# A change to a kernel

A Trainium2 kernel in raw Bass for eight cores. Each change is traced through the code before it is run; then its result is given, and at the end why.

## The inputs

From the reference program:

~~~python
kernel_name = 'mk_prb_d1_jaxref_r4_0fa56d'
~~~

The reference program's inputs, by name, type and shape, before any split over the cores:

~~~text
L0_attn_hidden_states: float32 [1, 2048, 512]
L0_attn_Wq: float32 [512, 512]
L0_attn_Wk: float32 [512, 512]
L0_attn_Wv: float32 [512, 512]
L0_attn_Wo: float32 [512, 512]
L0_attn_Wg1: float32 [16, 512]
L0_attn_Wg2: float32 [512, 16]
L0_attn_o_norm_weight: float32 [16]
L0_ffn_A: float32 [8, 64, 512]
L0_ffn_B: float32 [8, 512, 64]
L0_ffn_Wr: float32 [8, 512]
L0_ffn_br: float32 [8]
~~~

## The kernel

This version passes the check below. Parts that the changes do not touch are left out, as marked.

~~~python
from contextlib import ExitStack
import numpy as np
import concourse.bass as bass
from concourse import mybir
CORES = 8
P = 128
S = 2048
D = 512
NH = 32
HD = 16
HH = HD // 2
CH = 64
NCH = S // CH
# ... lines 14 to 16 left out
KT = D // P
ST = S // P
BW = 512
NB = S // BW
NQ = S // CORES
QT = NQ // P
VW = HD + 1
# ... lines 24 to 33 left out
HIT = 2.0e38
# ... lines 35 to 42 left out
Q_AT = {"C": 0, "D": CH, "B": 2 * CH, "A": 3 * CH}
KEYS = {"A": (192, 512), "B": (128, 1024), "C": (64, 1536), "D": (0, 2048)}
RUN0 = [("B", i) for i in range(2)] + [("C", i) for i in range(3)]
RUN1 = [("A", 0)] + [("D", i) for i in range(4)]
NP_ = len(RUN0)
assert all(KEYS[q][1] == BW * sum(1 for r in RUN0 + RUN1 if r[0] == q) for q in "ABCD")
# ... lines 49 to 63 left out
for _g, _banks in enumerate(GROUPS):
    for _b, _tiles in enumerate(_banks):
        _at = _b * BW
# ... lines 67 to 69 left out
        assert _at <= (_b + 1) * BW and (_at == (_b + 1) * BW or _b == len(_banks) - 1)
# ... lines 71 to 79 left out
UNITS = [(1, g, n) for n in range(NB - 1) for g in range(2)] + [(1, 0, NB - 1), (0, 0, 0), (1, 1, NB - 1), (0, 1, 0)]
# ... lines 81 to 92 left out
def unit_width(u):
    return BW if UNITS[u][0] else NQ
# ... lines 95 to 128 left out
def build(nc, x, xt, xq, wqkv, wlr, wg2, wo, wa, wb, onorm, br, rope, ropeq, krows, cbias, fut, perm, identf, identb, tri,
# ... lines 130 to 133 left out
    xr = x.rearrange("(n p) d -> p n d", p=P)
    xqr = xq.rearrange("(n p) d -> p n d", p=P)
    outr = out.rearrange("(n p) d -> p n d", p=P)
    with ExitStack() as ctx:
        def sb(name, shape, dt):
            return ctx.enter_context(nc.sbuf_tensor(name, shape, dt))
        def sem(name):
            return ctx.enter_context(nc.semaphore(name))
        ps = ctx.enter_context(nc.psum_tensor("ps", [P, 8, BW], F32))
        ARENA = 15750
        arena = sb("arena", [P, ARENA], F32)
        place = {"A": 0, "B": 0}
        def carve(stage, words):
            at = place[stage]
            place[stage] = at + words
            assert place[stage] <= ARENA, (stage, place)
            return arena[:, at:at + words]
        xh = sb("xh", [P, 2, KT, BW], F32R)
        xl = sb("xl", [P, 2, KT, BW], F32R)
        wh = sb("wh", [P, 2, KT, D], F32R)
        wl = sb("wl", [P, 2, KT, D], F32R)
        xnq = sb("xnq", [P, KT, NQ], F32)
        idf = sb("idf", [P, P], F32)
        idb = sb("idb", [P, P], BF16)
        tri_sb = sb("tri_sb", [P, CH], BF16)
        own_sb = sb("own_sb", [P, 2, P], BF16)
        cbias_sb = sb("cbias_sb", [P, QT, NCH], F32)
        fut_sb = sb("fut_sb", [P, QT, NCH], BF16)
        pick_sb = sb("pick_sb", [P, QT, NP_], F32)
        lr = sb("lr", [P, NQ], F32)
        vall = sb("vall", [P, NH * ST * VW], F32)
        v4 = vall[:].rearrange("p (h t w) -> p h t w", h=NH, t=ST)
        kstack = sb("kstack", [P, RING, S], BF16)
        qstack = sb("qstack", [P, NH, NQ], BF16)
        mstack = sb("mstack", [P, NH, NCH], BF16)
        maskq = sb("maskq", [P, NH, QT, NCH], BF16)
# ... lines 170 to 175 stand in the diff
        wa_sb = wq_sb
        rot = carve("A", 8 * BW).rearrange("p (s k c) -> p s k c", s=4, k=2)
        cs = carve("A", 4 * BW).rearrange("p (s k c) -> p s k c", s=2, k=2)
        csq = carve("A", 2 * NQ).rearrange("p (k c) -> p k c", k=2)
        parts = carve("A", 4 * NPART * BW).bitcast(BF16).rearrange("p (s k a c) -> p s k a c", s=4, k=2, a=NPART)
        wlr_sb = carve("A", KT * 24).rearrange("p (k n) -> p k n", k=KT)
        stats = carve("A", 4 * 6).rearrange("p (t k) -> p t k", t=4)
        mv = carve("A", 4 * 2).rearrange("p (t k) -> p t k", t=4)
        rstd = carve("A", NB * 4).rearrange("p (n t) -> p n t", n=NB)
        LP = NE + 7
        lg = carve("A", QT * LP).rearrange("p (t e) -> p t e", t=QT)
        lghit = carve("A", QT * LP).rearrange("p (t e) -> p t e", t=QT)
        lmax8 = carve("A", QT * 8).rearrange("p (t e) -> p t e", t=QT)
        lexp = carve("A", QT * NE).rearrange("p (t e) -> p t e", t=QT)
        lsum = carve("A", QT)
        br_sb = carve("A", NE)
        wg2_sb = carve("A", D)
        ew = sb("ew", [P, QT, NE], F32)
        ksum = sb("ksum", [P, 4, NCH], F32)
        kmT = cs[:, 0].rearrange("p k c -> p (k c)")[:, 0:4 * P]
        kmean = sb("kmean", [P, 4, NCH], F32)
        kmp = sb("kmp", [P, 4, NPART, NCH], BF16)
        perm_sb = sb("perm_sb", [P, NCH], F32)
        PROBS = 3
        prob = carve("B", PROBS * 2 * BW).rearrange("p (s c) -> p s c", s=PROBS)
        stage = carve("B", 2 * HB * NQ).rearrange("p (s c) -> p s c", s=2 * HB)
        sq_first = carve("B", KT * NQ)
        hw = sq_first.rearrange("p (t n) -> p t n", t=QT)
        assert place["B"] == KT * D + 4 * 2 * BW
        sig = carve("B", KT * NQ).rearrange("p (k c) -> p k c", k=KT)
        merged = carve("B", 2 * NQ).rearrange("p (s c) -> p s c", s=2)
        GW = NCH + TOPK
        gate = carve("B", HB * QT * GW).rearrange("p (h t c) -> p h t c", h=HB, t=QT)
        ghit = carve("B", HB * QT * GW).rearrange("p (h t c) -> p h t c", h=HB, t=QT)
        top8 = carve("B", HB * QT * 8).rearrange("p (h t c) -> p h t c", h=HB, t=QT)
        mxp = carve("B", 2 * NP_).rearrange("p (s k) -> p s k", s=2)
        mxs = carve("B", QT * NP_).rearrange("p (t k) -> p t k", t=QT)
        sel_sb = carve("B", 2 * 32).rearrange("p (s k) -> p s k", s=2)
        means_sb = carve("B", 2 * 32).rearrange("p (s k) -> p s k", s=2)
        onorm_sb = carve("B", 2)
        scratch = carve("B", 1)
        norm = carve("B", QT * NH).rearrange("p (t n) -> p t n", t=QT)
        wo_sb = carve("B", KT * D).rearrange("p (k n) -> p k n", k=KT)
        xres = carve("B", QT * D).rearrange("p (t d) -> p t d", t=QT)
        u_sb = carve("B", KT * NQ).rearrange("p (k c) -> p k c", k=KT)
        assert place["B"] >= 8704 + 2 * NPART * BW
        wb_sb = carve("B", KT * D).rearrange("p (k n) -> p k n", k=KT)
        esum = carve("B", QT * D).rearrange("p (t d) -> p t d", t=QT)
        hm = stage[:, 0:KT, :]
        late = qstack[:].rearrange("p h c -> p (h c)").bitcast(F32)
        sq_at = [sq_first[:, NQ * i:NQ * (i + 1)] for i in range(NHB // 2)] + [late[:, NQ * i:NQ * (i + 1)] for i in range(NHB // 2)]
        z = late[:, KT * NQ:2 * KT * NQ].rearrange("p (k c) -> p k c", k=KT)
        wide = late[:, 3 * KT * NQ:3 * KT * NQ + QT * D].rearrange("p (t n) -> p t n", t=QT)
        ms_sb = late[:, 2 * KT * NQ:2 * KT * NQ + NQ]
        osb = late[:, 2 * KT * NQ:2 * KT * NQ + QT * D].rearrange("p (t d) -> p t d", t=QT)
        wah, wal = xh[:, 0], xl[:, 0]
        xnh, xnl = wh[:, 0, :, 0:NQ], wl[:, 0, :, 0:NQ]
# ... lines 233 to 239 stand in the diff
        w_centred = sem("w_centred")
        spread_done = sem("spread_done")
        folded = sem("folded")
        xq_ready = sem("xq_ready")
        ld_id = sem("ld_id")
        ld_wk = [sem(f"ld_wk{i}") for i in range(KT)]
        ld_wv = sem("ld_wv")
        ld_rope = [sem(f"ld_rope{i}") for i in range(2)]
        ld_ropeq = sem("ld_ropeq")
        ld_wq = sem("ld_wq")
        ld_small = sem("ld_small")
        ld_const = sem("ld_const")
        ld_rows = sem("ld_rows")
        ld_wb = sem("ld_wb")
        ld_res = sem("ld_res")
        ld_b = sem("ld_b")
        ld_gate = sem("ld_gate")
        wh_done = sem("wh_done")
        wl_done = sem("wl_done")
        wlv_done = sem("wlv_done")
        xh_done = sem("xh_done")
        ln_step = sem("ln_step")
        ln_sqrt = sem("ln_sqrt")
        ln_inv = sem("ln_inv")
        tp_done = sem("tp_done")
        x_split = sem("x_split")
# ... lines 266 to 335 left out
            b = 2 + 2 * (i % 2)
            return ps[:, b:b + 2, :].rearrange("p b c -> p (b c)")
        PV = ps[:, 6, 0:NQ]
        MISC = ps[:, 7, :]
        MISCB = MISC.bitcast(BF16)
        block = ctx.enter_context(nc.Block())
        def lowest(ops, eng, v):
            wd = unit_width(v)
            eng.wait_ge(mid_done, v + 1)
            wait(eng, lo_done, v)
            ops.tensor_tensor(parts[:, v % 4, :, 2, 0:wd], rot[:, v % 4, :, 0:wd], parts[:, v % 4, :, 1, 0:wd],
                              ALU.subtract).then_inc(lo_done, 1)
        def residual(ops, eng, v):
            w, g, n = UNITS[v]
            wd = unit_width(v)
            eng.wait_ge(hi_done, v + 1)
            wait(eng, ks_done, sum(1 for i in UNITS[:v + 1] if i[0]))
            wait(eng, res_done, v)
            ops.tensor_tensor(rot[:, v % 4, :, 0:wd], rot[:, v % 4, :, 0:wd], parts[:, v % 4, :, 0, 0:wd],
                              ALU.subtract).then_inc(res_done, 1)
        def masked(ops, eng, bt):
            eng.wait_ge(tk_step, 3 * bt + 3)
            mq = maskq[:, HB * bt:HB * bt + HB, :, :]
            ops.tensor_scalar(mq, ghit[:, :, :, 0:NCH], HIT, MASK, ALU.is_lt, ALU.mult).then_inc(mk_step, 1)
            eng.wait_ge(mk_step, bt + 1)
            ops.tensor_tensor(mq, mq, fut_sb[:].unsqueeze(1).broadcast_to((P, HB, QT, NCH)), ALU.add).then_inc(mask_ready, 1)
# ... lines 362 to 371 stand in the diff
                sp.dma_start(raw[:, 0, k, :], wqkv[1, :, k, :]).then_inc(ld_wk[k], 16)
            for k in range(KT):
                sp.dma_start(xt_sb[:, k, :], xt[:, k, 0:BW]).then_inc(ld_xt0[k], 16)
            sp.dma_start(raw[:, 1], wqkv[2]).then_inc(ld_wv, 16)
# ... lines 376 to 381 stand in the diff
            sp.dma_start(br_sb, br.partition_broadcast(P)).then_inc(ld_small, 16)
            sp.dma_start(perm_sb[0:NCH, :], perm).then_inc(ld_small, 16)
# ... lines 384 to 390 stand in the diff
                             (fut_sb[:], fut), (pick_sb[:], pick)):
                sp.dma_start(dst, src).then_inc(ld_const, 16)
            sp.wait_ge(proj_read, first_unit(0) + 2)
            load_rope(2)
            def load_parts(dst, src, done):
                for a, (r0, r1) in enumerate(PART_ROWS):
                    n = (r1 - r0) // HD
                    sp.dma_start(dst[r0:r1], src[a].unsqueeze(1).broadcast_to((HD, n) + tuple(src.shape[2:]))).then_inc(done, 16)
            def load_stack(h):
                load_parts(kstack[:, h % RING, :], k_parts[:, h], ld_stack[h % RING])
            def store_parts(u):
                w, g, n = UNITS[u]
                sp.wait_ge(lo_done, u + 1)
                wd = unit_width(u)
                dst = (q_parts, k_parts)[w]
                for half in range(2):
                    sp.dma_start(
                        dst[:, 16 * g:16 * g + 16].rearrange("a h (d two) c -> two (h d) a c", two=2)
# ... lines 409 to 420 stand in the diff
                store_parts(u)
            def store_means(g):
                sp.wait_ge(km_step, 4 * (g + 1))
                sp.dma_start(m_parts[16 * g:16 * g + 16].rearrange("h (d two) a c -> (h d) two (a c)", two=2),
                             kmp[:, 2 * g:2 * g + 2, :, :].rearrange("p i a c -> p i (a c)")).then_inc(st_km[g], 16)
            def load_means(g):
                sp.wait_ge(st_km[g], 16)
                for a, (r0, r1) in enumerate(PART_ROWS):
                    n = (r1 - r0) // HD
                    for i in range(n):
                        sp.dma_start(mstack[r0 + i:r1:n, 16 * g:16 * g + 16, :],
                                     m_parts[16 * g:16 * g + 16, :, a, :].rearrange("h d c -> d h c")).then_inc(ld_m[g], 16)
            def load_queries(g):
                for s, n in slot_uses(0, g):
                    sp.wait_ge(st_part[s], 32 * n)
                for r0, r1 in PART_ROWS:
                    n = (r1 - r0) // HD
                    for a in range(n):
                        sp.dma_start(qstack[r0 + a:r1:n, 16 * g:16 * g + 16, :],
                                     q_parts[a, 16 * g:16 * g + 16].rearrange("h d c -> d h c")).then_inc(ld_q[g], 16)
            sp.wait_ge(proj_done, NU)
            sp.dma_start(wa_sb, wa).then_inc(ld_gate, 16)
            store_parts(6)
            store_means(0)
            store_parts(7)
            load_means(0)
            sp.wait_ge(ln_step, 3 * NB)
# ... lines 448 to 463 left out
            sp.wait_ge(x_split, NB * KT)
# ... lines 465 to 480 left out
        def _(pe):
# ... lines 482 to 493 left out
            def spread(n):
                if n == 0:
                    pe.wait_ge(ld_id, 16)
                pe.wait_ge(ln_inv, n + 1)
                wait(pe, v_read, (0, 4, 8, 8)[n])
                wait(pe, folded, n)
                for t in range(4):
                    mm = pe.matmul(ps[:, ROW_BANK, t * P:(t + 1) * P], rstd[:, n, t:t + 1].broadcast_to((P, P)), idf[:],
                                   start=True, stop=True)
                mm.then_inc(spread_done, 1)
            def turn_queries():
                pe.wait_ge(xq_ready, 1)
                for k in range(KT):
                    for t in range(QT):
                        mm = pe.transpose(ps[:, TURN_BANK + k // 2, (k % 2) * NQ + t * P:(k % 2) * NQ + (t + 1) * P],
                                          x_sb[:, t, k * P:(k + 1) * P], idf[:])
                mm.then_inc(tp_done, 1)
            def project_first(u):
                for k in range(KT):
                    pe.wait_ge(wl_done, k + 1)
                    pe.wait_ge(x_split, k + 1)
                    for half in range(2):
                        m = 2 * UNITS[u][1] + half
                        for a, b in ((wh, xh), (wl, xh), (wh, xl)):
                            mm = pe.matmul(pbank(u, half), a[:, 0, k, m * P:(m + 1) * P], b[:, 0, k, :],
                                           start=(k == 0 and a is wh and b is xh), stop=(k == KT - 1 and b is xl))
                mm.then_inc(proj_done, 1)
            def project_keys(u, half):
# ... lines 522 to 525 left out
                for k in range(KT):
                    if half == 0:
                        pe.wait_ge(wl_done, k + 1)
                        pe.wait_ge(x_split, KT * n + k + 1)
                    for a, b in ((wh, xh), (wl, xh), (wh, xl)):
                        mm = pe.matmul(pbank(u, half), a[:, 0, k, m * P:(m + 1) * P], b[:, n % 2, k, :],
                                       start=(k == 0 and a is wh and b is xh), stop=(k == KT - 1 and b is xl))
# ... lines 533 to 544 left out
            def v_tile(t):
# ... lines 546 to 553 left out
                for k in range(KT):
                    for a, b in ((xh, wh), (xh, wl), (xl, wh)):
                        mm = pe.matmul(ps[:, V_BANKS[t % len(V_BANKS)], :], a[:, n % 2, k, at:at + P], b[:, 1, k, :],
                                       start=(k == 0 and a is xh and b is wh), stop=(k == KT - 1 and a is xl))
# ... lines 558 to 613 left out
            def piece(h, n):
# ... lines 615 to 621 left out
                for quad in range(4):
                    q, r = (RUN0, RUN1)[quad // 2][n]
                    at, o = 32 * quad, S1[i % 2][32 * quad:32 * quad + 32, :]
                    key, q0 = KEYS[q][0] + BW * r, Q_AT[q] + 32 * (quad % 2)
                    mm = pe.matmul(o, qstack[0:P - 1, h, q0:q0 + 32], kstack[0:P - 1, h % RING, key:key + BW],
# ... lines 627 to 657 left out
            def turn_means(g):
                pe.wait_ge(ks_done, key_sums_before(UNITS.index((1, g, NB - 1)) + 1))
# ... lines 660 to 665 left out
                for i in range(2 * g, 2 * g + 2):
                    mm = pe.matmul(MISC[:, i * NCH:(i + 1) * NCH], kmT[0:NCH, i * P:(i + 1) * P], perm_sb[0:NCH, :],
                                   start=True, stop=True)
                mm.then_inc(misc_done, 1)
            def first_gates_ready():
                pe.wait_ge(ld_q[0], 96)
                pe.wait_ge(ld_const, 16 * 6)
            def gate_factor():
                pe.wait_ge(proj_read, NU)
                pe.wait_ge(ld_gate, 32)
                for j in range(KT):
                    pe.matmul(ps[:, 2 + j // 2, (j % 2) * NQ:(j % 2 + 1) * NQ], wg2_sb[0:HD, j * P:(j + 1) * P], lr[0:HD, :],
                              start=True, stop=True).then_inc(g_done, 1)
            keep_busy(WARM_UP)
            weight_mean(0)
            project_first(0)
            weight_mean(1)
            project_keys(1, 0)
            project_keys(1, 1)
            spread(0)
            turn_queries()
            for n in range(NB - 1):
                if n:
                    u = first_unit(n)
                    project_keys(u, 0)
                    project_keys(u, 1)
# ... lines 692 to 703 stand in the diff
            project_keys(8, 1)
            turn_means(0)
            project_queries(9)
            order_means(0)
            v_tile(8)
            turn_logits()
            v_tile(9)
            turn_means(1)
            v_tile(10)
            order_means(1)
            v_tile(11)
            gate_factor()
            v_tile(12)
            first_gates_ready()
            first_gates(0)
            v_tile(13)
            v_tile(14)
            first_gates(1)
            v_tile(15)
            def expert(t):
                if t == 0:
                    pe.wait_ge(sig_done, 2)
                    pe.wait_ge(xn_split, 1)
                for k in range(KT):
                    if t == 0:
                        pe.wait_ge(wa_split, k + 1)
# ... lines 730 to 824 left out
                    pe.wait_ge(s1_read, len(S1_USES))
                    mean_squares([0, 2, 4, 6, 1, 3, 5])
                if h == NH - 1:
                    turn_squares(0)
                if h < NH:
                    values(h, 0)
                if h + 2 < NH:
                    piece(h + 2, 4)
                if merge_after(h) is not None:
                    merge(merge_after(h))
                if h == HB - 1:
                    pe.wait_ge(ld_b, 16 * 4)
            mean_squares([NHB - 1])
            for j in range(KT - 1):
                widen(j)
            turn_squares(1)
            output(0)
            widen(KT - 1)
            for j in range(1, KT):
                output(j)
        @block.scalar
        def _(act):
            def deviations(n):
                act.wait_ge(ln_step, 3 * n + 3)
                nc.scalar.activation(rstd[:, n, :], rstd[:, n, :], ACT.Sqrt).then_inc(ln_sqrt, 1)
            def token_high(b, k):
# ... lines 851 to 860 stand in the diff
            def query_rows():
                act.wait_ge(tp_done, 1)
                turned = ps[:, TURN_BANK:TURN_BANK + 2, :].rearrange("p b (k c) -> p (b k) c", c=NQ)
                nc.scalar.copy(xnq[:, :, 0:CH], turned[:, :, CH:2 * CH])
                nc.scalar.copy(xnq[:, :, CH:2 * CH], turned[:, :, 0:CH])
                nc.scalar.copy(xnq[:, :, 2 * CH:NQ], turned[:, :, 2 * CH:NQ]).then_inc(xnq_ready, 1)
            def v_copy(t):
                if t == 0:
                    act.wait_ge(ones_set, 1)
                if t % 4 == 0:
                    act.wait_ge(ln_inv, t // 4 + 1)
                act.wait_ge(v_done, t + 1)
                nc.scalar.activation(v4[:, :, t, 0:HD], ps[:, V_BANKS[t % len(V_BANKS)], :].rearrange("p (h d) -> p h d", h=NH),
                                     ACT.Copy, scale=rstd[:, t // 4, t % 4:t % 4 + 1]).then_inc(v_read, 1)
            def high(u):
                wd = unit_width(u)
                act.wait_ge(rot_done, u + 1)
                if u >= 4:
                    act.wait_ge(st_part[u % 4], 32 * (u // 4))
                nc.scalar.copy(parts[:, u % 4, :, 0, 0:wd], rot[:, u % 4, :, 0:wd]).then_inc(hi_done, 1)
            def middle(u):
                wd = unit_width(u)
                act.wait_ge(res_done, u + 1)
                nc.scalar.copy(parts[:, u % 4, :, 1, 0:wd], rot[:, u % 4, :, 0:wd]).then_inc(mid_done, 1)
            act.wait_ge(mean_set, 1)
            nc.scalar.activation(mv[:, 0, 0:1], mean_sb[:, 0:1], ACT.Sqrt).then_inc(sqrt_loaded, 1)
            for k in range(KT):
                weight_high(k)
                token_high(0, k)
            deviations(0)
            for i in range(2):
                act.wait_ge(w_centred, KT + i + 1)
                nc.scalar.copy(wh[:, 1, 2 * i:2 * i + 2, :].rearrange("p k n -> p (k n)"),
# ... lines 894 to 936 stand in the diff
            high(9)
            middle(8)
            v_copy(9)
            middle(9)
            turned_means(1)
            act.wait_ge(ld_gate, 32)
            nc.scalar.copy(xnh, xnq[:]).then_inc(xn_high, 1)
            v_copy(10)
            v_copy(11)
            nc.scalar.copy(wah, wa_sb).then_inc(wa_high, 1)
            act.wait_ge(rt_step, 3)
            nc.scalar.activation(lexp, lexp, ACT.Exp).then_inc(rt_exp, 1)
            for i in range(2):
                act.wait_ge(g_done, 2 * i + 2)
                nc.scalar.activation(sig[:, 2 * i:2 * i + 2, :].rearrange("p k c -> p (k c)"), ps[:, 2 + i, :],
                                     ACT.Sigmoid).then_inc(sig_done, 1)
            for t in range(12, ST):
                v_copy(t)
            def first_mask_rows():
                act.wait_ge(misc_done, misc_at("masks", 0) + 1)
                nc.scalar.copy(qstack[KR:P, 0:HB, :].rearrange("p h c -> p (h c)"), MISCB[KR:P, :]).then_inc(misc_read, 1)
            def max_rows(h):
                act.wait_ge(misc_done, misc_at("max", h) + 1)
                heads = rows_of(h)
                nc.scalar.copy(qstack[KR:P, h:heads[-1] + 1:2, :],
                               MISCB[KR:P, 0:NQ * len(heads)].rearrange("p (h c) -> p h c", c=NQ)).then_inc(misc_read, 1)
            def hidden(i):
                act.wait_ge(ht_done, i + 1)
                nc.scalar.copy(hm[:, :, i * P:(i + 1) * P], ps[:, 4 + i, :].rearrange("p (k c) -> p k c", k=KT)).then_inc(hm_done, 1)
            def expert_sums(t):
                act.wait_ge(e_done, t + 1)
                nc.scalar.copy(esum[:, t, :], ps[:, 4 + t, :]).then_inc(e_read, 1)
# ... lines 969 to 982 left out
            def evacuate(h):
# ... lines 984 to 986 left out
                nc.scalar.copy(stage[:, h % (2 * HB), :], PV).then_inc(pv_read, 1)
            def merged_rows(bt):
# ... lines 989 to 991 left out
                nc.scalar.copy(merged[:, bt % 2, :], MISC[:, 0:NQ]).then_inc(misc_read, 1)
# ... lines 993 to 1007 left out
                if h < NH:
                    exponential(h, 1)
                if h + 1 < NH:
                    max_rows(h + 1)
                if h < NH:
                    exponential(h, 2)
            merged_rows(NHB - 1)
            def output_high(j):
                act.wait_ge(z_done, j + 1)
                nc.scalar.copy(zh[:, j, :], z[:, j, :]).then_inc(z_high, 1)
            act.wait_ge(ms_done, 2)
            nc.scalar.copy(ms_sb[32 * (KT - 1):P, :], ps[32 * (KT - 1):P, 1, 0:NQ]).then_inc(ms_read, 1)
            output_high(0)
            roots(1)
            output_high(1)
            output_high(2)
            output_high(3)
        @block.vector
        def _(dve):
            def centre(k):
                dve.wait_ge(w_mean, 1)
                nc.vector.tensor_tensor(raw[:, 0, k, :], raw[:, 0, k, :], ps[:, W_MEAN[0], :], ALU.subtract).then_inc(w_centred, 1)
            def centre_pair(i):
                dve.wait_ge(w_mean, 2)
                nc.vector.tensor_tensor(raw[:, 1, 2 * i:2 * i + 2, :], raw[:, 1, 2 * i:2 * i + 2, :],
                                        ps[:, W_MEAN[1], :].unsqueeze(1).broadcast_to((P, 2, D)), ALU.subtract).then_inc(w_centred, 1)
# ... lines 1034 to 1040 stand in the diff
                    cp = nc.vector.bn_aggr(mv[:, t, :], stats[:, t, :])
                cp.then_inc(ln_step, 1)
                dve.wait_ge(ln_step, 3 * n + 2)
                nc.vector.tensor_scalar(rstd[:, n, :], mv[:, :, 1], LN_EPS, None, ALU.add).then_inc(ln_step, 1)
            def inverse_deviations(n):
                dve.wait_ge(ln_sqrt, n + 1)
                nc.vector.reciprocal(rstd[:, n, :], rstd[:, n, :]).then_inc(ln_inv, 1)
            def normalise_queries():
                dve.wait_ge(ln_inv, 1)
                for t in range(QT):
                    cp = nc.vector.tensor_scalar(x_sb[:, t, :], x_sb[:, t, :], mv[:, t, 0:1], rstd[:, 0, t:t + 1],
                                                 ALU.subtract, ALU.mult)
                cp.then_inc(xq_ready, 1)
            def fold(n):
                dve.wait_ge(ld_rope[n % 2], 16 * (n // 2 + 1))
                dve.wait_ge(spread_done, n + 1)
                nc.vector.tensor_tensor(cs[:, n % 2], cs[:, n % 2], ps[:, ROW_BANK, :].unsqueeze(1).broadcast_to((P, 2, BW)),
                                        ALU.mult).then_inc(folded, 1)
            def route():
                nc.vector.memset(lg[:, :, NE:LP], SENT)
                nc.vector.memset(lmax8, SENT)
                dve.wait_ge(ld_small, 48)
                dve.wait_ge(misc_done, misc_at("logits", 0) + 1)
                nc.vector.tensor_tensor(
                    lg[:, :, 0:NE], MISC[:, 0:48].rearrange("p (t r) -> p t r", t=QT)[:, :, 16:16 + NE],
                    br_sb.unsqueeze(1).broadcast_to((P, QT, NE)), ALU.add).then_inc(misc_read, 1)
                dve.wait_ge(misc_read, misc_at("logits", 0) + 1)
                nc.vector.tensor_reduce(lmax8[:, :, 0:1], lg[:, :, 0:NE], AX.X, ALU.max).then_inc(rt_step, 1)
                dve.wait_ge(rt_step, 1)
                for t in range(QT):
                    cp = nc.vector.match_replace(lghit[:, t, :], lmax8[:, t, :], lg[:, t, :], HIT)
                cp.then_inc(rt_step, 1)
                nc.vector.tensor_tensor(lexp, lg[:, :, 0:NE], lmax8[:, :, 0:1].broadcast_to((P, QT, NE)),
                                        ALU.subtract).then_inc(rt_step, 1)
            def route_weight():
                dve.wait_ge(rt_exp, 1)
                nc.vector.tensor_reduce(lsum, lexp, AX.X, ALU.add).then_inc(rt_step, 1)
                dve.wait_ge(rt_step, 4)
                nc.vector.tensor_scalar(lsum, lsum, float(RANK), None, ALU.mult).then_inc(rt_step, 1)
                dve.wait_ge(rt_step, 5)
                nc.vector.reciprocal(lsum, lsum).then_inc(rt_step, 1)
                dve.wait_ge(rt_step, 6)
                nc.vector.scalar_tensor_tensor(out=ew[:], in0=lghit[:, :, 0:NE], scalar=HIT,
                                               in1=lsum.unsqueeze(2).broadcast_to((P, QT, NE)),
                                               op0=ALU.is_equal, op1=ALU.mult).then_inc(rt_step, 1)
            def weight_low(k):
                dve.wait_ge(wh_done, k + 1)
                nc.vector.tensor_tensor(wl[:, 0, k, :], raw[:, 0, k, :], wh[:, 0, k, :].bitcast(F32), ALU.subtract).then_inc(wl_done, 1)
# ... lines 1089 to 1095 stand in the diff
                wd = unit_width(u)
                if w:
                    dve.wait_ge(folded, n + 1)
                else:
                    dve.wait_ge(ld_ropeq, 16)
                dve.wait_ge(proj_done, u + 1)
                wait(dve, rot_done, u - 1)
                lo, hi = pbank(u, 0), pbank(u, 1)
                tab = cs[:, n % 2] if w else csq
                cos, sin = tab[:, 0], tab[:, 1]
                pr = prod[:, u % 2, :, 0:wd]
                nc.vector.tensor_tensor(pr[:, 0], lo, cos, ALU.mult)
                nc.vector.tensor_tensor(pr[:, 1], hi, sin, ALU.mult)
                nc.vector.tensor_tensor(pr[:, 2], lo, sin, ALU.mult)
                nc.vector.tensor_tensor(pr[:, 3], hi, cos, ALU.mult).then_inc(proj_read, 1)
            def key_sums(v):
                w, g, n = UNITS[v]
                dve.wait_ge(rot_done, v + 1)
                nc.vector.tensor_reduce(ksum[:, 2 * g:2 * g + 2, 8 * n:8 * n + 8],
                                        rot[:, v % 4].rearrange("p a (c k) -> p a c k", k=CH), AX.X,
                                        ALU.add).then_inc(ks_done, 1)
            nc.vector.memset(mean_sb, 1.0 / D).then_inc(mean_set, 1)
            for k in range(KT):
                centre(k)
            for k in range(KT):
                weight_low(k)
                token_low(0, k)
            dve.wait_ge(sqrt_loaded, 1)
            statistics(0)
            inverse_deviations(0)
# ... lines 1126 to 1159 stand in the diff
            rotate(7)
            key_sums(6)
            rotate(8)
            def split_means(g):
                at = misc_at("km ordered", g)
                dve.wait_ge(misc_done, at + 1)
                here = slice(2 * g, 2 * g + 2)
                sums = MISC[:, 2 * g * NCH:(2 * g + 2) * NCH].rearrange("p (i c) -> p i c", i=2)
                nc.vector.tensor_scalar(kmp[:, here, 0, :], sums, 1.0 / CH, None, ALU.mult).then_inc(km_step, 1)
                dve.wait_ge(km_step, 4 * g + 1)
                nc.vector.scalar_tensor_tensor(out=kmean[:, here, :], in0=sums, scalar=1.0 / CH, in1=kmp[:, here, 0, :],
                                               op0=ALU.mult, op1=ALU.subtract).then_inc(km_step, 1)
                nc.vector.scalar_tensor_tensor(out=kmp[:, here, 1, :], in0=sums, scalar=1.0 / CH, in1=kmp[:, here, 0, :],
                                               op0=ALU.mult, op1=ALU.subtract).then_inc(misc_read, 1)
                dve.wait_ge(km_step, 4 * g + 2)
                dve.wait_ge(misc_read, at + 1)
                nc.vector.tensor_tensor(kmp[:, here, 2, :], kmean[:, here, :], kmp[:, here, 1, :], ALU.subtract).then_inc(km_step, 2)
            rotate(9)
            split_means(0)
            key_sums(8)
            route()
            residual(nc.vector, dve, NU - 1)
            split_means(1)
            lowest(nc.vector, dve, NU - 1)
            route_weight()
            dve.wait_ge(xn_high, 1)
# ... lines 1186 to 1198 left out
            def largest(bt, r):
# ... lines 1200 to 1203 left out
                for t in range(QT):
                    cp = nc.vector.max(top8[:, r, t, :], gate[:, r, t, 0:NCH])
                if r == HB - 1:
                    cp.then_inc(tk_step, 1)
            def chosen(bt, r):
# ... lines 1209 to 1213 left out
                for t in range(QT):
                    cp = nc.vector.match_replace(ghit[:, r, t, :], top8[:, r, t, :], gate[:, r, t, :], HIT)
                if r == HB - 1:
                    cp.then_inc(tk_step, 1)
# ... lines 1218 to 1296 left out
                    nc.vector.tensor_copy(ms_sb[0:32 * (KT - 1), :], ps[0:32 * (KT - 1), 1, 0:NQ]).then_inc(ms_read, 1)
            evacuate(NH - 1)
            def output_low(j):
                dve.wait_ge(z_high, j + 1)
                nc.vector.tensor_tensor(zl[:, j, :], z[:, j, :], zh[:, j, :].bitcast(F32), ALU.subtract).then_inc(z_split, 1)
            inverse(0)
            normed(0)
            normed(1)
            output_low(0)
            inverse(1)
            normed(2)
            output_low(1)
            normed(3)
            output_low(2)
            output_low(3)
            dve.wait_ge(res_ready, 1)
            for t in range(QT):
                dve.wait_ge(o_done, t + 1)
                nc.vector.tensor_tensor(osb[:, t, :], ps[:, 6 * t, :], xres[:, t, :], ALU.add).then_inc(o_read, 1)
        @block.gpsimd
        def _(pool):
            for i in range(2):
                pool.wait_ge(wh_done, KT + i + 1)
                nc.gpsimd.tensor_tensor(wl[:, 1, 2 * i:2 * i + 2, :].rearrange("p k n -> p (k n)"),
                                        raw[:, 1, 2 * i:2 * i + 2, :].rearrange("p k n -> p (k n)"),
                                        wh[:, 1, 2 * i:2 * i + 2, :].rearrange("p k n -> p (k n)").bitcast(F32),
# ... lines 1323 to 1328 stand in the diff
                pool.wait_ge(proj_read, u + 1)
                wait(pool, lo_done, u - 3)
                pr = prod[:, u % 2, :, 0:wd]
                nc.gpsimd.tensor_tensor(rot[:, u % 4, 0, 0:wd], pr[:, 0], pr[:, 1], ALU.subtract)
                nc.gpsimd.tensor_tensor(rot[:, u % 4, 1, 0:wd], pr[:, 2], pr[:, 3], ALU.add).then_inc(rot_done, 1)
            for n in range(2):
                u = first_unit(n)
                rotation_sums(u)
                rotation_sums(u + 1)
                for v in (u, u + 1):
                    residual(nc.gpsimd, pool, v)
                for v in (u, u + 1):
                    lowest(nc.gpsimd, pool, v)
            rotation_sums(4)
            residual(nc.gpsimd, pool, 4)
            rotation_sums(5)
            lowest(nc.gpsimd, pool, 4)
            rotation_sums(6)
            residual(nc.gpsimd, pool, 5)
            lowest(nc.gpsimd, pool, 5)
            rotation_sums(7)
            residual(nc.gpsimd, pool, 6)
            residual(nc.gpsimd, pool, 7)
            lowest(nc.gpsimd, pool, 6)
            lowest(nc.gpsimd, pool, 7)
            rotation_sums(8)
# ... lines 1355 to 1392 left out
def kernel(L0_attn_hidden_states, L0_attn_Wq, L0_attn_Wk, L0_attn_Wv, L0_attn_Wo, L0_attn_Wg1, L0_attn_Wg2,
# ... lines 1394 to 1400 left out
    x = np.asarray(L0_attn_hidden_states).reshape(NCH, CH, D)
    halves = np.arange(D).reshape(2, 16, 2, HH).transpose(0, 2, 1, 3).reshape(-1)
# ... lines 1403 to 1406 left out
    after = np.arange(CH)[None, :] > np.arange(CH)[:, None]
# ... lines 1408 to 1427 left out
    rows = np.arange(D).reshape(KT, 2, HB, HD).transpose(0, 2, 1, 3).reshape(-1)
    shared = {
        "wqkv": wqkv, "wlr": wlr, "wg2": np.ascontiguousarray(np.asarray(L0_attn_Wg2).T[:, rows]),
        "wo": tiled(np.asarray(L0_attn_Wo).T[rows]), "wa": tiled(np.asarray(L0_ffn_A).reshape(NE * RANK, D).T),
        "wb": tiled(np.asarray(L0_ffn_B).transpose(0, 2, 1).reshape(NE * RANK, D)),
# ... lines 1433 to 1441 left out
    for c in range(CORES):
# ... lines 1443 to 1452 left out
        maps.append({
            "x": np.ascontiguousarray(x[keys].reshape(S, D)), "xt": tiled(x[keys].reshape(S, D).T), "xq": np.ascontiguousarray(x[mine].reshape(NQ, D)),
# ... lines 1455 to 1458 left out
    names = ["x", "xt", "xq", "wqkv", "wlr", "wg2", "wo", "wa", "wb", "onorm", "br", "rope", "ropeq", "krows", "cbias", "fut",
# ... lines 1460 to 1462 left out
    out = nc.dram_tensor("out", (NQ, D), F32, kind="ExternalOutput").ap()
    build(nc, *args, out)
    r = run_bass_kernel_spmd(nc, maps, core_ids=list(range(CORES)))
    y = np.empty((NCH, CH, D), np.float32)
    for c in range(CORES):
        y[queries[c]] = r.results[c]["out"].reshape(QT * 2, CH, D)
    return y.reshape(1, S, D)
~~~

## The check

Each version is built for the chip and then run in the instruction-level simulator with its race detector on. The run must end, and the outputs must be finite and agree with the reference within bounds. A version can fail by a data race, a semaphore race, a deadlock, NaN or inf, wrong values, a read of memory that it has not written, or a refusal by the build. The simulator fills memory that was never written with NaN and refuses most reads of bytes that still belong to an earlier tile.

## Change 1, to the kernel above

~~~diff
--- before.py
+++ after.py
@@ -170,6 +170,11 @@
         raw = vall[:, 0:2 * KT * D].rearrange("p (w k n) -> p w k n", w=2, k=KT)
         tokens = qstack[:].rearrange("p h c -> p (h c)").bitcast(F32).rearrange("p (s t d) -> p s t d", s=2, d=D)
         x_sb, xt_sb = tokens[:, 0], tokens[:, 1]
+        early = vall[:, 2 * KT * D:4 * KT * D].rearrange("p (s t d) -> p s t d", s=2, d=D)
+        def x_of(n):
+            return early[:, 0] if n == 1 else x_sb
+        def xt_of(n):
+            return early[:, 1] if n == 1 else xt_sb
         mean_sb = maskq[:].rearrange("p h t c -> p (h t c)").bitcast(F32)[:, 0:P]
         wq_sb = carve("A", KT * D).rearrange("p (k n) -> p k n", k=KT)
         prod = kstack[:].rearrange("p s c -> p (s c)").bitcast(F32).rearrange("p (s k c) -> p s k c", s=2, k=4)
@@ -233,7 +238,7 @@
         woh, wol = wh[:, 1], wl[:, 1]
         zh, zl = xh[:, 1, :, 0:NQ], xl[:, 1, :, 0:NQ]
         ld_x = [sem(f"ld_x{i}") for i in range(NB)]
-        ld_xt = sem("ld_xt")
+        ld_xt = [sem(f"ld_xt_{i}") for i in range(2)]
         ld_xt0 = [sem(f"ld_xt0_{i}") for i in range(KT)]
         mean_set = sem("mean_set")
         w_mean = sem("w_mean")
@@ -362,10 +367,11 @@
         @block.sync
         def _(sp):
             def load_x(b):
-                sp.dma_start(x_sb, xr[:, 4 * b:4 * b + 4, :]).then_inc(ld_x[b], 16)
+                sp.dma_start(x_of(b), xr[:, 4 * b:4 * b + 4, :]).then_inc(ld_x[b], 16)
             def load_xt(b):
-                sp.wait_ge(x_split, KT * b)
-                sp.dma_start(xt_sb, xt[:, :, b * BW:(b + 1) * BW]).then_inc(ld_xt, 16)
+                if b > 1:
+                    sp.wait_ge(x_split, KT * (1, 3)[b - 2])
+                sp.dma_start(xt_of(b), xt[:, :, b * BW:(b + 1) * BW]).then_inc(ld_xt[b % 2], 16)
             def load_rope(n):
                 sp.dma_start(cs[:, n % 2], rope[:, :, n * BW:(n + 1) * BW]).then_inc(ld_rope[n % 2], 16)
             for k in range(KT):
@@ -376,6 +382,7 @@
             load_x(0)
             sp.dma_start(idf[:], identf).then_inc(ld_id, 16)
             load_rope(0)
+            load_x(1)
             load_xt(1)
             load_rope(1)
             sp.dma_start(wlr_sb, wlr).then_inc(ld_small, 16)
@@ -384,7 +391,7 @@
             sp.dma_start(wg2_sb[0:HD, :], wg2).then_inc(ld_gate, 16)
             load_xt(2)
             sp.wait_ge(tp_done, 1)
-            load_x(1)
+            load_x(2)
             sp.dma_start(wq_sb, wqkv[0]).then_inc(ld_wq, 16)
             sp.dma_start(csq, ropeq).then_inc(ld_ropeq, 16)
             for dst, src in ((idb[:], identb), (tri_sb[:], tri), (own_sb[:], own), (cbias_sb[:], cbias),
@@ -409,12 +416,10 @@
                         [half][:, :, n * BW:n * BW + wd],
                         parts[:, u % 4, half, :, 0:wd]).then_inc(st_part[u % 4], 16)
             load_xt(3)
-            sp.wait_ge(ln_step, 3 * 2)
-            load_x(2)
+            sp.wait_ge(ln_step, 3 * 3)
+            load_x(3)
             store_parts(0)
             store_parts(1)
-            sp.wait_ge(ln_step, 3 * 3)
-            load_x(3)
             sp.wait_ge(proj_read, first_unit(1) + 2)
             load_rope(3)
             for u in range(2, 6):
@@ -692,12 +697,13 @@
                     spread(n)
                     project_keys(u + 1, 0)
                     project_keys(u + 1, 1)
+                if n == NB - 2:
+                    spread(NB - 1)
                 if n < NB - 2:
                     for t in range(4 * n, 4 * n + 4):
                         v_tile(t)
             project_keys(6, 0)
             project_keys(6, 1)
-            spread(NB - 1)
             low_rank()
             project_queries(7)
             project_keys(8, 0)
@@ -851,10 +857,10 @@
                 if b == 0:
                     act.wait_ge(ld_xt0[k], 16)
                 else:
-                    act.wait_ge(ld_xt, 16 * b)
+                    act.wait_ge(ld_xt[b % 2], 16 * ((b + 1) // 2))
                 if b > 1 and k == 0:
                     act.wait_ge(v_done, 4 * (b - 1))
-                nc.scalar.copy(xh[:, b % 2, k, :], xt_sb[:, k, :]).then_inc(xh_done, 1)
+                nc.scalar.copy(xh[:, b % 2, k, :], xt_of(b)[:, k, :]).then_inc(xh_done, 1)
             def weight_high(k):
                 act.wait_ge(w_centred, k + 1)
                 nc.scalar.copy(wh[:, 0, k, :], raw[:, 0, k, :]).then_inc(wh_done, 1)
@@ -894,43 +900,43 @@
                                raw[:, 1, 2 * i:2 * i + 2, :].rearrange("p k n -> p (k n)")).then_inc(wh_done, 1)
             for k in range(KT):
                 token_high(1, k)
+            deviations(1)
             query_rows()
             v_copy(0)
             high(0)
             v_copy(1)
+            v_copy(2)
             high(1)
+            v_copy(3)
             middle(0)
-            v_copy(2)
-            deviations(1)
-            middle(1)
-            v_copy(3)
             for k in range(KT):
                 token_high(2, k)
+            middle(1)
+            deviations(2)
             high(2)
             v_copy(4)
+            high(3)
             v_copy(5)
-            high(3)
-            deviations(2)
+            middle(2)
             v_copy(6)
-            middle(2)
+            middle(3)
+            deviations(3)
             v_copy(7)
             for k in range(KT):
                 token_high(3, k)
-            middle(3)
             high(4)
-            deviations(3)
             middle(4)
             high(5)
             high(6)
             middle(5)
             act.wait_ge(misc_done, misc_at("low rank", 0) + 1)
             nc.scalar.copy(lr[0:24, :], MISC[0:24, 0:NQ]).then_inc(misc_read, 1)
-            high(7)
-            middle(6)
             def turned_means(g):
                 act.wait_ge(misc_done, misc_at("km turned", g) + 1)
                 nc.scalar.copy(kmT[0:NCH, 2 * g * P:(2 * g + 2) * P], MISC[0:NCH, 2 * g * P:(2 * g + 2) * P]).then_inc(misc_read, 1)
             turned_means(0)
+            high(7)
+            middle(6)
             middle(7)
             high(8)
             v_copy(8)
@@ -1034,7 +1040,7 @@
             def statistics(n):
                 dve.wait_ge(ld_x[n], 16)
                 for t in range(4):
-                    cp = nc.vector.bn_stats(stats[:, t, :], x_sb[:, t, :])
+                    cp = nc.vector.bn_stats(stats[:, t, :], x_of(n)[:, t, :])
                 cp.then_inc(ln_step, 1)
                 dve.wait_ge(ln_step, 3 * n + 1)
                 for t in range(4):
@@ -1089,7 +1095,7 @@
             def token_low(b, k):
                 n = KT * b + k
                 dve.wait_ge(xh_done, n + 1)
-                nc.vector.tensor_tensor(xl[:, b % 2, k, :], xt_sb[:, k, :], xh[:, b % 2, k, :].bitcast(F32),
+                nc.vector.tensor_tensor(xl[:, b % 2, k, :], xt_of(b)[:, k, :], xh[:, b % 2, k, :].bitcast(F32),
                                         ALU.subtract).then_inc(x_split, 1)
             def rotate(u):
                 w, g, n = UNITS[u]
@@ -1126,34 +1132,32 @@
             normalise_queries()
             centre_pair(0)
             centre_pair(1)
+            statistics(1)
             for k in range(KT):
                 token_low(1, k)
+            inverse_deviations(1)
             fold(0)
             rotate(0)
             rotate(1)
             key_sums(0)
             key_sums(1)
-            statistics(1)
-            inverse_deviations(1)
+            statistics(2)
             for k in range(KT):
                 token_low(2, k)
+            inverse_deviations(2)
             fold(1)
             rotate(2)
             rotate(3)
             key_sums(2)
             key_sums(3)
-            statistics(2)
-            inverse_deviations(2)
-            token_low(3, 0)
-            token_low(3, 1)
+            statistics(3)
+            inverse_deviations(3)
+            for k in range(KT):
+                token_low(3, k)
             fold(2)
             rotate(4)
-            token_low(3, 2)
-            token_low(3, 3)
-            statistics(3)
             key_sums(4)
             rotate(5)
-            inverse_deviations(3)
             key_sums(5)
             fold(3)
             rotate(6)
@@ -1323,6 +1327,8 @@
                                         ALU.subtract).then_inc(wlv_done, 1)
             pool.wait_ge(wlv_done, 2)
             pool.wait_ge(wl_done, KT)
+            pool.wait_ge(x_split, 2 * KT)
+            pool.wait_ge(ln_step, 3 + 1)
             nc.gpsimd.memset(v4[:, :, :, HD:VW], 1.0).then_inc(ones_set, 1)
             def rotation_sums(u):
                 wd = unit_width(u)
~~~

### Trace

1. Hunks in order.
 - `early`, `x_of` and `xt_of` give block 1 its own views over `vall` words 2·KT·D to 4·KT·D.
 - `ld_xt` becomes two semaphores.
 - `load_xt` waits only for b>1, on x_split 4 and then 12.
 - `load_x(1)` is issued early. `load_x(2)` follows tp_done. `load_x(3)` follows ln_step 9 and moves ahead of `store_parts(0)`.
 - PE: `spread(NB - 1)` moves before `project_keys(6, …)`.
 - ACT: `token_high` has new waits, and copies, deviations and `turned_means(0)` are reordered.
 - DVE: statistics, inverses and token_low are reordered.
 - Pool: two waits are added before the ones memset.

2. Space and shape. `vall` has 32·16·17 = 8704 words. `raw` holds 0..4095 and `early` holds 4096..8191, so it is inside. With s=2 and d=512 the 4096 words give t=4, which matches `xr[:, 4:8, :]` (4×512) and `xt[:, :, 512:1024]` (KT=4 by 512). The views are fp32, as `x_sb` is, so each operand keeps its type.

3. Does anything overwrite `early` while it is live? `vall` is also `v4`. The first v4 writer is the Pool memset; `v_copy(0)` follows through `ones_set`. Pool now waits x_split 8 (after `token_low(1,3)`) and ln_step 4 (after the last `bn_stats` of block 1). ACT's reads of `xt_of(1)` precede each token_low through `xh_done`. Every reader of `early` is therefore finished, and the DMAs that wrote it landed before those readers passed ld_x[1] and ld_xt[1]. The `raw` readers are still covered by wlv_done 2 and wl_done 4.

4. Semaphore `ld_xt`. b=1: ld_xt[1] ≥ 16·(2//2) = 16. b=2: ld_xt[0] ≥ 16·(3//2) = 16, where load 2 is its only load. b=3: ld_xt[1] ≥ 16·2 = 32. Could load 3's increments meet b=1's wait? Load 3 is issued after x_split 12, which requires the block 1 copies to have passed. Two loads on ld_xt[1] are never in flight together.

5. Reuse of `xt_sb`. Load 2 waits x_split 4·1 = 4, so block 0's subtractions, and the copies before them, are done. Load 3 waits 4·3 = 12: blocks 0, 1 and 2 are split. Both writes are ordered.

6. Reuse of `x_sb`. Block 0 is normalised in place and transposed by `turn_queries`; tp_done 1 comes after both, then `load_x(2)`. `load_x(3)` waits ln_step 9, the last step of `statistics(2)`. `statistics(n)` waits its own ld_x[n]. The removed `3 * 2` wait protected block 1 in `x_sb`, which no longer lives there.

7. `mv` and `stats`. `statistics(1)` overwrites mv after `normalise_queries`; both are on DVE, and the aggregate comes behind ln_step 4. stats is overwritten only after the earlier aggregate's count was waited for (2, then 5, then 8). ln_step has one incrementing engine, and its order is still blocks 0,1,2,3, so 3n+1, 3n+2 and 3n+3 keep their meaning. ACT runs deviations 0,1,2,3; DVE inverts 0,1,2,3.

8. Opening trips, looking for a cycle. ACT: token_high(1), deviations(1) (ln_step 6), query_rows, v_copy(0). DVE: statistics(1), token_low(1), inverse(1) on ln_sqrt 2, fold(0). deviations(1) depends only on statistics(1), and query_rows on PE's transposes, which need ln_inv 1 and x_split 4. v_copy(0) needs ones_set, which needs x_split 8, before fold(0) on DVE. No loop appears.

9. Middle trips. ACT's token_high(2,0) waits v_done 4; v tiles 0–3 do not need middle(0). Before it, high(0), high(1) and middle(0) need rot_done 2 and res_done 1. Pool gives these after proj_read 2 and key_sums(0); DVE issues key_sums(0) and key_sums(1) before `statistics(2)`. token_low(2) then completes x_split 12. inverse(2) waits deviations(2), which follows middle(1). middle(1) needs residual(1), so hi_done 2 and ks_done 2, both already issued. Closed.

10. Block 3. DVE waits at inverse(3) before fold(2). ACT reaches deviations(3) after high(2), high(3), middle(2), middle(3) and v_copy(4..6). high(3) needs rot_done 4, from rotate(2) and rotate(3), which precede `statistics(3)`. middle(3) needs ks_done 4, and `key_sums(3)` precedes it too. `statistics(3)` needs load_x(3): SP has passed proj_read 2, x_split 12 and ln_step 9. It is not behind `store_parts(0)` now. v_copy(7) gives v_read 8 for `spread(2)`, while token_high(3,0) needs v_done 8. Neither needs fold(2). DVE finishes token_low(3), then fold(2) receives spread_done 3. Closed.

11. xh/xl slots. Block 3 overwrites slot 1 after v_done 8, and block 2 overwrites slot 0 after v_done 4. PE starts and completes matmuls in program order, as the Trainium skill on TensorE states, so the projections of those blocks are also finished.

12. Moved `spread(3)`: waits ln_inv 4 (DVE before fold(2)), v_read (0,4,8,8)[3] = 8, and folded 3 (fold(2)). PE has issued project_keys(5) already, so DVE can go on through rotate(5). Could unit 6's projection now land on ROW_BANK before fold(3)? The bank constants are not printed. In the old order unit 6's banks had to survive spread(3) until rotate(6), which follows fold(3), so they are disjoint from ROW_BANK. low_rank, unit 7 and unit 8 already followed the spread. v_tile(8) still comes later; its wait is not shown and its position relative to the spread is unchanged.

13. ACT's `turned_means(0)` before high(7): PE's turn_means(0) follows unit 8 and needs key_sums(6), hence rot_done 7. Pool reaches rotation_sums(6) after lowest(4), which needs middle(4), earlier on ACT. Likely: Units 7 and 8 need only PSUM reads by rotate(6) and rotate(7). Pool may stop at residual(7) for high(7), but nothing before turn_means(0) needs that residual. kmT overlays `cs[:, 0]`: its last readers are rotate(4) and rotate(5), before key_sums(6).

14. SP tail. high(4) waits st_part[0] 32, from `store_parts(0)`, behind load_x(3). That load depends on ln_step 9 only, long before high(4). load_rope(3) waits proj_read 4; fold(3) waits 32 on ld_rope[1]. Closed. The one extra semaphore is a small growth; the total is not printed.

15. Weighing. No fault follows from the printed lines. The riskiest new access is block 1's tokens under `v4`, closed by `pool.wait_ge(x_split, 2 * KT)` with `pool.wait_ge(ln_step, 3 + 1)`. The next is the reordered waits, which reach no cycle. What remains uncertain is the omitted PE waits. The forecast is that the version passes.

Verdict before the run: it passes the check (chance of passing: 88 in 100).

### Result

The version passed the check. It also gave the right result on a Trainium2 chip.

## Why change 1 passed

A near version failed with a semaphore race:

~~~text
SemaphoreRace: Activation (I-3852) waits for semaphore $104 ld_xt >= 16, which can be met by SP (I-65) (incremented it to 16) and also by SP (I-72) (incremented it to 32): on hardware the wait may pass after either.
~~~

From that version to this one:

~~~diff
--- before.py
+++ after.py
@@ -239,5 +239,5 @@
         zh, zl = xh[:, 1, :, 0:NQ], xl[:, 1, :, 0:NQ]
         ld_x = [sem(f"ld_x{i}") for i in range(NB)]
-        ld_xt = sem("ld_xt")
+        ld_xt = [sem(f"ld_xt_{i}") for i in range(2)]
         ld_xt0 = [sem(f"ld_xt0_{i}") for i in range(KT)]
         mean_set = sem("mean_set")
@@ -372,5 +372,5 @@
                 if b > 1:
                     sp.wait_ge(x_split, KT * (1, 3)[b - 2])
-                sp.dma_start(xt_of(b), xt[:, :, b * BW:(b + 1) * BW]).then_inc(ld_xt, 16)
+                sp.dma_start(xt_of(b), xt[:, :, b * BW:(b + 1) * BW]).then_inc(ld_xt[b % 2], 16)
             def load_rope(n):
                 sp.dma_start(cs[:, n % 2], rope[:, :, n * BW:(n + 1) * BW]).then_inc(ld_rope[n % 2], 16)
@@ -858,5 +858,5 @@
                     act.wait_ge(ld_xt0[k], 16)
                 else:
-                    act.wait_ge(ld_xt, 16 * b)
+                    act.wait_ge(ld_xt[b % 2], 16 * ((b + 1) // 2))
                 if b > 1 and k == 0:
                     act.wait_ge(v_done, 4 * (b - 1))
~~~

The place easiest to break is ACT's wait for block 1's tokens. Block 1 now has its own buffer, so `load_xt(2)` waits only for x_split 4·1 = 4. It can be in flight together with `load_xt(1)`, before ACT has passed block 1's wait.

With one `ld_xt`, the wait `>= 16` could be met by either load. The near version's message says so: I-65 takes `ld_xt` to 16 and I-72 takes it to 32. These are loads 1 and 2, the first two increments that SP issues on that semaphore. The kernel before the change also used one semaphore, but `sp.wait_ge(x_split, KT * b)` held load 2 until 8, after block 1 was split.

The line that keeps it right is `.then_inc(ld_xt[b % 2], 16)`. Load 2 counts alone on `ld_xt[0]`. Load 3 shares `ld_xt[1]` with load 1, but it is issued after x_split 12, when ACT's wait for 16 has passed. The message gives the rule. The Trainium skill on DMA adds that two DMAs in flight on one semaphore can fill each other's count, and advises one semaphore per in-flight slot.

The second risk is `v4` over `early`. Pool's waits for x_split 8 and ln_step 4 put the memset after block 1's last readers. A version without them is not run.

The trace in hindsight. The forecast was right. Step 4 decided it: thresholds 16, 16 and 32, and load 3 issued after x_split 12. It did not spell out that loads 1 and 2 overlap, which is why the split is needed. Step 3 closed the overlay.

Step 14 is false in "depends on ln_step 9 only": SP also passes the x_split 12 wait of `load_xt(3)` before it, among earlier waits, as step 10 had listed. No cycle follows.

Step 12 inferred that unit 6's banks are disjoint from `ROW_BANK`, and step 13 said "Units 7 and 8 need only PSUM reads by rotate(6) and rotate(7)", where the reads are those by rotate(5) and rotate(6); the PE waits for those reads are left out. The simulator pass settles for this build that no cycle or race was found there; the chip run separately gave the right result.

To carry over. When a load gets its own buffer and its wait is loosened, check whether it can now be in flight with a neighbouring load on the same semaphore, before the earlier load's wait has passed.
